# Graph message-passing layer with edge and node networks over 200000 edges

A Trainium2 kernel in raw Bass, and a series of changes to it. Each change is traced through the code, then its result is given.

The kernel walks the edges in 104 rounds of four steps, each step taking four scheduled tiles of 128 edges. Per step the sync engine loads indices and edge attributes, the GPSIMD engine gathers table rows into `ring` (in the first 98 rounds), and the PE forms the edge pre-activations in `pb[2]`, one-hot transposes in `oht_ps`, counts in `q` and destination sums in `pb[3]`. The scalar engine applies Relu and evacuates the transposes, and the vector engine builds one-hots two steps ahead, turns the counts into scatter positions and adds the sums into `acc`. Finished edge records are scattered to `records` in DRAM and read back by window for the source sums, after which the node network runs. Semaphores that count steps, v = `i * R + r + 1`, order the engines, and each DMA adds 16 to its semaphore.

## The inputs

The reference program's inputs, by name, type and shape:

~~~text
x: float32 [12500, 32]
src: int32 [200000]
dst: int32 [200000]
edge_attr_16: float32 [200000, 16]
L0_gnn_Wf1: float32 [80, 64]
L0_gnn_bf1: float32 [64]
L0_gnn_Wf2: float32 [64, 64]
L0_gnn_bf2: float32 [64]
L0_gnn_Wn1: float32 [64, 64]
L0_gnn_bn1: float32 [64]
L0_gnn_Wn2: float32 [64, 32]
L0_gnn_bn2: float32 [32]
~~~

## The kernel

This version passes the check below. Parts that the changes do not touch are left out, as marked.

~~~python
from contextlib import ExitStack
import concourse.bass as bass
from concourse import mybir
P = 128
F32 = mybir.dt.float32
BF16 = mybir.dt.bfloat16
I32 = mybir.dt.int32
U32 = mybir.dt.uint32
ALU = mybir.AluOpType
ACT = mybir.ActivationFunctionType
AX = mybir.AxisListType.X
N, D, E, EA, HID = 12500, 32, 200000, 16, 64
NB = -(-N // P)
U = 4
R = 4
NBP = -(-(NB + 1) // (2 * U)) * 2 * U
NG = NBP // U
W = U * R
NI = -(-(-(-E // P) + NB) // W)
J = NI * W
EP = (-(-E // P) + W) * P
NP, NC = 125, E // 125
REC = HID + 3
ACC = HID + 1
FAR = 32768
BIG = float(1 << 22)
JC = J // 4
DA, DB, HC = 13, 8, 800
EA_PARTS = 8
H3 = 3 * D
SW = 4
TW = -(-(-(-E // P)) // W)
RING = 16
RG = 8 * W
NTW = TW
# ... lines 36 to 38 left out
    def __init__(self, eng, sem, tick=None):
        self.eng, self.sem, self.n, self.base, self.tick = eng, sem, 0, 0, tick
    def link(self, ins):
        self.n += 1
        ins.then_inc(self.sem, 1)
        return self.n
    def wait(self, mark=None):
        self.eng.wait_ge(self.sem, self.base + (self.n if mark is None else mark))
        if self.tick is not None:
            self.eng.sem_inc(self.tick, 1)
    def step(self, ins):
        self.link(ins)
        self.wait()
def bcast(ap, n):
    return ap.unsqueeze(2).broadcast_to([ap.shape[0], ap.shape[1], n])
def bcast_mid(ap, n):
    return ap.unsqueeze(1).broadcast_to([ap.shape[0], n, ap.shape[1]])
def build(nc, x, sd, ea, w12_in, w3_in, wf2e_in, wn1_in, bn1_in, wn2_in, bn2_in, out):
    with ExitStack() as ctx:
        def sb(name, shape, dt=F32):
            return ctx.enter_context(nc.sbuf_tensor(name, shape, dt))
        def sem(name):
            return ctx.enter_context(nc.semaphore(name))
        def sems(name, n):
            return [sem(f"{name}{i}") for i in range(n)]
        def dram(name, shape, dt=F32):
            return nc.dram_tensor(name, shape, dt).ap()
# ... lines 66 to 107 left out
        LN_ = NBP * D
# ... lines 109 to 129 left out
        A_, B_ = DA * HC // 2, DB * HC // 2
# ... lines 131 to 178 left out
        ohs = sb("ohs", [P, 2, U, NB], BF16)
        prod = sb("prod", [P, U, NB])
        pos = sb("pos", [P, R, U], I32)
        q_row = sb("q_row", [P, 2, NB])
        oht = sb("oht", [P, 2, U, P])
        oht_h = oht[:, 0, :, :].rearrange("p u n -> p (u n)").bitcast(BF16).rearrange("p (k u n) -> p k u n", k=2, u=U)
        cmb_all = sb("cmb", [P, R, U, P])
        cmb = cmb_all[0:H3 + 1 + EA, :, :, :]
        t2s = cmb_all[:, 0:2, :, :]
        before_b = ohd_h[:, :, :, :].rearrange("p k u n -> p (k u n)").bitcast(F32)
        hs, hT = (before_b[:, m * 2 * P:(m + 1) * 2 * P].rearrange("p (k n) -> p k n", k=2) for m in range(2))
        rf = sb("rf", [P, U, ACC])
        junk_d = ohd[:, :, :, :].rearrange("p k u n -> p (k u n)")[:, 0:NC // 2].bitcast(BF16)
        ge = oht[:, :, :, :].rearrange("p k u n -> p (k u n)")[0:NB, 0:J // 2].bitcast(BF16)
        s_oh = [ohd[:, 0, :, :], ohd[:, 1, :, :], oht[:, 0, :, :], oht[:, 1, :, :]]
        src_row = sb("src_row", [P, SW, W])
        didx = sb("didx", [P, SW, W, 2], I32)
        h2g = ring_flat[:, LN_:LN_ + RING * W * D].rearrange("p (t f) -> p t f", f=D)
        assert LN_ + RING * W * D <= RG * P
# ... lines 198 to 213 left out
        pb = [ctx.enter_context(nc.psum_tensor(f"bank{i}", [P, 512], F32)) for i in range(8)]
# ... lines 215 to 230 left out
        first_in, lt_ready, row_ps, row_ready, rows_in = sem("first_in"), sem("lt_ready"), sem("row_ps"), sem("row_ready"), sem("rows_in")
        start_ready = sem("start_ready")
        n_ready, tiles_ready, tend_ready = sem("n_ready"), sem("tiles_ready"), sem("tend_ready")
        ge_ready, sched_ps, sched_read, sched_done = sem("ge_ready"), sem("sched_ps"), sem("sched_read"), sem("sched_done")
        viol_ready, viol_in, flag_ready = sem("viol_ready"), sem("viol_in"), sem("flag_ready")
        fb_ld, fb_sc = sem("fb_ld"), sems("fb_sc", EA // 2 + 1)
        ld_sd, ld_ea, gat, sct = sems("ld_sd", R), sems("ld_ea", R), sems("gat", R), sems("sct", R)
        ohd_ready, ohs_ready, tp_ready, oht_ready = sem("ohd_ready"), sem("ohs_ready"), sem("tp_ready"), sem("oht_ready")
        q_ready, q_read, pos_ready = sem("q_ready"), sem("q_read"), sem("pos_ready")
        pre_ready, relu_ready, sum_ready, acc_done = sem("pre_ready"), sem("relu_ready"), sem("sum_ready"), sem("acc_done")
        pool_tick, act_tick, pe_tick, dve_tick = sem("pool_tick"), sem("act_tick"), sem("pe_tick"), sem("dve_tick")
        dve_d = sem("dve_d")
        ld_srec = sems("ld_srec", SW)
        src_row_copied = sem("src_row_copied")
        src_rows_ready, phot_ready = sem("src_rows_ready"), sem("phot_ready")
        pair_ready, soh_ready, ssum_ready, dve_s = sem("pair_ready"), sem("soh_ready"), sem("ssum_ready"), sem("dve_s")
        accs_ready, accT_ps, accT_ready = sem("accs_ready"), sem("accT_ps"), sem("accT_ready")
        wf2T_ps, wf2T_ready, wflow_ps, wflow_ready = sem("wf2T_ps"), sem("wf2T_ready"), sem("wflow_ps"), sem("wflow_ready")
        node_ps, node_ready = sem("node_ps"), sem("node_ready")
# ... lines 250 to 258 left out
        N_FULL = N // P
        N_TAIL = N - N_FULL * P
        def four(eng, row, j0, top):
            return nc.values_load_multi_w_load_instructions(
                row[0:1, bass.ds(j0, U)], engines=[eng.engine], min_val=0, max_val=top,
                skip_runtime_bounds_check_because="the schedule clamps it to this range")[1]
        def window_of(eng, row, j0, top):
            return nc.values_load_multi_w_load_instructions(
                row[0:1, bass.ds(j0, W)], engines=[eng.engine], min_val=0, max_val=top,
                skip_runtime_bounds_check_because="the schedule clamps it to this range")[1]
        def rounds(eng, body):
            body(0, True, False)
            with eng.Fori(1, NI - 1) as i:
                body(i, False, False)
            body(NI - 1, False, True)
        def rounds_of(eng, n, body):
            body(0, True, False)
            with eng.Fori(1, n - 1) as i:
                body(i, False, False)
            body(n - 1, False, True)
        def span(eng, a, b, body):
            if b - a == 1:
                body(a, False, False)
            else:
                with eng.Fori(a, b) as i:
                    body(i, False, False)
        def ea_part(c):
            n = EP // EA_PARTS
            return tuple(t[:, c * n:(c + 1) * n].rearrange("f (a e) -> f a e", e=n // 16) for t in (by_d_ea, ea))
        @block.sync
        def _(sp):
# ... lines 290 to 292 left out
            for to, of in ((w12[:, :, :].rearrange("p u c -> p (u c)"), w12_in), (w3[:, :], w3_in), (wf2e[:, :], wf2e_in), (wn1[:, :], wn1_in),
                           (bn1c[:, :], bn1_in), (wn2[:, :, :].rearrange("p k f -> p (k f)"), wn2_in), (bn2r[:, :], bn2_in)):
                sp.dma_start(to, of).then_inc(w_in, 16)
            sp.dma_start(by_d_sd.rearrange("(p c) f -> p (c f)", p=EP // P), sd.rearrange("(p c) f -> p (c f)", p=EP // P)).then_inc(by_d_copied, 16)
            def store_t2(i, first, last):
                for k in range(2):
                    sp.wait_ge(t2s_ready, i * 2 + k + 1)
                    sp.dma_start(t2_rows[bass.ds((i * 2 + k) * (U * P), U * P), :].rearrange("(u p) f -> p u f", p=P),
                                 t2s[:, k, :, :]).then_inc(t2_written[k], 16)
            rounds_of(sp, NG // 2, store_t2)
            sp.wait_ge(sched_done, 1)
            sp.wait_ge(rearranged, 1)
            sp.wait_ge(by_d_copied, 16)
            sp.wait_ge(ea_first, 16)
            def load_sources(i, m):
                sp.dma_start(sidx[:, m, :, :], by_d_sd[bass.ds(i * (W * P), W * P), :].rearrange("(t p) k -> p t k", p=P)).then_inc(ld_nat[m], 16)
            def load_edges(i, m, first, sources):
                if sources:
                    load_sources(i + 1, (m + 1) % 8)
                for r in range(R):
                    at = four(sp, e0[1], i * W + r * U, EP - W * P)
                    if not first:
                        sp.wait_ge(relu_ready, i * R + r + 1 - R)
                    for u in range(U):
                        sp.dma_start(rec_i[:, r, u, :], by_d_sd[bass.ds(at[u], P), :]).then_inc(ld_sd[r], 16)
                    for u in range(U):
                        sp.dma_start(cmb[H3 + 1:H3 + 1 + EA, r, u, :], by_d_ea[:, bass.ds(at[u], P)]).then_inc(ld_ea[r], 16)
            load_sources(0, 0)
            for k in range(2):
                sp.wait_ge(t2_written[k], 16 * (NG // 2))
            for m in range(8):
                load_edges(m, m, m == 0, True)
            sp.wait_ge(ea_copied, 16 * (EA_PARTS - 1))
            sp.dma_start(records[E:EP - W * P, :], tail_rec[0:EP - W * P - E, :]).then_inc(tail_written, 16)
            sp.dma_start(records[EP - W * P:EP, :].rearrange("(t p) f -> p t f", p=P), bcast_mid(tail_rec[:, :], W)).then_inc(tail_written, 16)
            with sp.Fori(1, NTW // 8) as s:
                for m in range(8):
                    load_edges(s * 8 + m, m, False, True)
            for m in range(8):
                load_edges(NTW // 8 * 8 + m, m, False, m < NTW % 8 - 1)
            sp.wait_ge(sched_done, 2)
            for r in range(R):
                sp.wait_ge(sct[r], 16 * U * NI)
            sp.wait_ge(tail_written, 32)
            def load_records(i, first, last):
                for w in range(SW):
                    at = nc.values_load_multi_w_load_instructions(
                        window[0:1, bass.ds(i * SW + w, 1)], engines=[sp.engine], min_val=0, max_val=EP - W * P,
                        skip_runtime_bounds_check_because="the schedule clamps it to this range")[1][0]
                    if not first:
                        sp.wait_ge(ssum_ready, (i * SW + w + 1) * R - SW * R)
                    sp.dma_start(srec[w], records[bass.ds(at, W * P), :].rearrange("(t p) c -> p t c", p=P)).then_inc(ld_srec[w], 16)
            rounds_of(sp, NI // SW, load_records)
            sp.wait_ge(h2_ready, 1)
            sp.dma_start(h2_rows.rearrange("(b p) f -> p b f", p=P), h[:, :, :]).then_inc(h2_written, 16)
            def load_dst(i, first, windows=SW):
                for w in range(windows):
                    if not first:
                        sp.wait_ge(gh[w], 16 * W * i)
                    sp.dma_start(didx[:, w, :, :], records[bass.ds((i * SW + w) * (W * P), W * P), HID + 1:REC].bitcast(I32)
                                 .rearrange("(t p) c -> p t c", p=P)).then_inc(ld_didx[w], 16)
# ... lines 354 to 364 left out
        FB_STEPS = 15
        def rearrange_edges(pool):
# ... lines 367 to 395 left out
            def prefix_rows(p):
                c = Chain(pool, fb_own3, pool_tick)
                c.base = p
                c.step(nc.gpsimd.tensor_tensor(fb_pT[:, bass.ds(p + 1, 1)], fb_pT[:, bass.ds(p, 1)], fb_cT[:, bass.ds(p, 1)], ALU.add))
# ... lines 400 to 403 left out
            def prefix_blocks(b):
                c = Chain(pool, fb_own4, pool_tick)
                c.base = b
                c.step(nc.gpsimd.tensor_tensor(fb_brow[:, bass.ds(b + 1, 1)], fb_brow[:, bass.ds(b, 1)], fb_trow[:, bass.ds(b, 1)], ALU.add))
# ... lines 408 to 417 left out
            def column(c):
                own = Chain(pool, fb_own, pool_tick)
                own.base = c * FB_STEPS + fixed
                pool.dma_start(fb_sd[:, :], sd_cols[:, bass.ds(c, 1), :].rearrange("p a k -> p (a k)")).then_inc(fb_ld, 16)
                pool.dma_start(fb_ea[:, :], ea_cols[:, :, bass.ds(c, 1)].rearrange("p f a -> p (f a)")).then_inc(fb_ld, 16)
                pool.wait_ge(fb_ld, 32 * (c + 1))
                pool.sem_inc(pool_tick, 1)
# ... lines 425 to 437 left out
                nc.gpsimd.indirect_dma_start(
                    out=by_d_sd, out_offset=bass.IndirectOffsetOnAxis(ap=fb_posi[:, :].bitcast(U32), axis=0),
                    in_=fb_sd[:, :], in_offset=None, bounds_check=last_row, oob_is_err=False).then_inc(fb_sc[EA // 2], 16)
                for f in range(EA):
                    nc.gpsimd.indirect_dma_start(
                        out=ea_flat, out_offset=bass.IndirectOffsetOnAxis(ap=fb_epos[:, f:f + 1].bitcast(U32), axis=0),
                        in_=fb_ea[:, f:f + 1], in_offset=None, bounds_check=last_at, oob_is_err=False).then_inc(fb_sc[f // 2], 16)
                for f in range(EA // 2):
                    pool.wait_ge(fb_sc[f], 32 * (c + 1))
# ... lines 447 to 452 left out
        def _(pool):
# ... lines 454 to 468 left out
            nc.gpsimd.iota(pick_i[:, :, :], [[-8, DA], [0, DB]], base=0, channel_multiplier=1)
            nc.gpsimd.memset(rf[:, :, HID:ACC], 1.0)
            own.wait(own.link(nc.gpsimd.iota(thr_col[:, :], [[0, 1]], base=0, channel_multiplier=P, allow_small_or_imprecise_dtypes=True)))
            for m, op in ((before, ALU.is_gt), (upto, ALU.is_ge), (ident, ALU.is_equal), (ident_h, ALU.is_equal), (before_h, ALU.is_gt)):
                ins = nc.gpsimd.affine_select(out=m[:, :], in_=ones[:, :], compare_op=op, fill=0.0, base=0,
                                              pattern=[[1, P]], channel_multiplier=-1)
            ins.then_inc(consts, 1)
            pool.wait_ge(viol_ready, 1)
            pool.dma_start(viol_row[:, :], viol[:, 2:3]).then_inc(viol_in, 16)
            pool.wait_ge(by_d_copied, 16)
            pool.wait_ge(flag_ready, 1)
            unsorted_edges = pool.value_load(flag[0:1, 0:1], min_val=0, max_val=1 << 20)
            with pool.If(unsorted_edges > 0):
                pool.wait_ge(ea_first, 16)
                pool.wait_ge(ea_copied, 16 * (EA_PARTS - 1))
                with nc.allow_non_contiguous_dma(reason="small"):
                    rearrange_edges(pool)
            with pool.Else():
                pool.sem_inc(pool_tick, 1)
            nc.gpsimd.memset(rec[:, :, :, HID:HID + 1], 1.0).then_inc(rearranged, 1)
            with nc.allow_non_contiguous_dma(reason="one index of each row"):
                pool.dma_start(first_i[:, :], by_d_sd[0:E, :].rearrange("(p c) k -> p c k", p=NP)[:, 0, 1:2]).then_inc(first_in, 16)
            pool.wait_ge(row_ready, 1)
            nc.gpsimd.indirect_dma_start(
                out=rows, out_offset=None, in_=by_d_sd[0:E, :].rearrange("(p c) k -> p (c k)", p=NP),
                in_offset=bass.IndirectOffsetOnAxis(ap=row_i[:, :].bitcast(U32), axis=0)).then_inc(rows_in, 16)
            for k in range(2):
                pool.wait_ge(t2_written[k], 16 * (NG // 2))
            pool.wait_ge(rearranged, 1)
            nc.gpsimd.memset(cmb[H3:H3 + 1, :, :, :], 1.0).then_inc(ones_set, 1)
            pool.wait_ge(gs_ready, 1)
            pool.wait_ge(lo_ready, 1)
            end = pool.to_reg(E - 1)
            def gather_t2(s, m, r):
# ... lines 503 to 505 left out
                for u in range(U):
                    nc.gpsimd.indirect_dma_start(
                        out=ring[:, m * W + r * U + u, :], out_offset=None, in_=t2_rows,
                        in_offset=bass.IndirectOffsetOnAxis(ap=sidx[:, m, r * U + u, 0:1].bitcast(U32), axis=0)).then_inc(gat[r], 16)
            def scatter_records(i, r):
                pool.wait_ge(pos_ready, i * R + r + 1)
                pool.sem_inc(pool_tick, 1)
                pool.wait_ge(relu_ready, i * R + r + 1)
                pool.sem_inc(pool_tick, 1)
                for u in range(U):
                    nc.gpsimd.indirect_dma_start(
                        out=records, out_offset=bass.IndirectOffsetOnAxis(ap=pos[:, r, u:u + 1].bitcast(U32), axis=0),
                        in_=rec[:, r, u, :], in_offset=None, bounds_check=end, oob_is_err=False).then_inc(sct[r], 16)
            def edges(s, gathers):
                for m in range(8):
                    for r in range(R):
                        m2, r2 = m + (r + 2) // R, (r + 2) % R
                        if m2 < gathers:
                            gather_t2(s + m2 // 8, m2 % 8, r2)
                        scatter_records(s * 8 + m, r)
            gather_t2(0, 0, 0)
            gather_t2(0, 0, 1)
# ... lines 528 to 530 left out
            edges(NTW // 8, NTW % 8)
            pool.wait_ge(pre_ready, NI * R)
            pool.wait_ge(sum_ready, NI * R)
            def src_one_hots(i, first, last):
                for w in range(SW):
                    pool.wait_ge(src_rows_ready, i * SW + w + 1)
                    pool.sem_inc(pool_tick, 1)
                    nc.gpsimd.tensor_copy(src_row[:, w, :], pairs[:, bass.ds((i * SW + w) * W, W), 0]).then_inc(src_row_copied, 1)
                    pool.wait_ge(src_row_copied, i * SW + w + 1)
                    pool.sem_inc(pool_tick, 1)
# ... lines 541 to 551 left out
            def gather_h2(i, first, windows=RING):
                for w in range(windows):
# ... lines 554 to 559 left out
                    for t in range(W):
                        nc.gpsimd.indirect_dma_start(
                            out=h2g[:, w * W + t, :], out_offset=None, in_=h2_rows,
                            in_offset=bass.IndirectOffsetOnAxis(ap=didx[:, k, t, 1:2].bitcast(U32), axis=0)).then_inc(gh[k], 16)
            gather_h2(0, True)
            with pool.Fori(1, TW // RING) as i:
# ... lines 566 to 568 left out
        def _(act):
            act.wait_ge(x_in, 16)
            for c in range(EA_PARTS):
                to, of = ea_part(c)
                act.dma_start(to, of).then_inc(ea_first if c == 0 else ea_copied, 16)
            act.wait_ge(wf2T_ps, 1)
            nc.scalar.activation(wf2T[:, :], pb[6][0:HID, 0:ACC], ACT.Copy).then_inc(wf2T_ready, 1)
# ... lines 576 to 582 left out
            def stage_h(i, k, first):
                if not first:
                    act.wait_ge(hsT_ready, i * 2 + k - 1)
                    act.sem_inc(act_tick, 1)
                nc.scalar.activation(hs[:, k, :].rearrange("p (u f) -> p u f", u=U), h[:, bass.ds((i * 2 + k) * U, U), :], ACT.Copy).then_inc(hs_ready, 1)
            def tables(i, first, last):
                for k in range(2):
                    act.wait_ge(hsT_ready, i * 2 + k + 1)
# ... lines 591 to 612 left out
            def transposed(i, r):
                v = i * R + r + 1
                act.wait_ge(tp_ready, v)
                nc.scalar.activation(oht_h[:, r % 2, :, :].rearrange("p u n -> p (u n)"), oht_ps, ACT.Copy).then_inc(oht_ready, 1)
            def expanded(i, r):
                v = i * R + r + 1
                act.wait_ge(hd_ps, v)
                act.sem_inc(act_tick, 1)
                nc.scalar.activation(cmb[0:H3, r, :, :].rearrange("p u n -> p (u n)"), pb[1][0:H3, :], ACT.Copy).then_inc(cmb_ready, 1)
                act.wait_ge(ohd_ready, v)
                act.sem_inc(act_tick, 1)
                nc.scalar.activation(ohd[:, r % 2, :, :], ohd_h[:, r % 2, :, :], ACT.Copy).then_inc(ohd32_ready, 1)
            def hidden(i, r, first):
                v = i * R + r + 1
                act.wait_ge(pre_ready, v)
                pre = pb[2][:, :].rearrange("p (u c) -> p u c", u=U)
                if not (first and r == 0):
                    act.wait_ge(sum_ready, v - 1)
                nc.scalar.activation(rf[:, :, 0:HID], pre[:, :, 0:HID], ACT.Relu)
                if not first:
                    act.wait_ge(sct[r], 16 * U * i)
                    act.sem_inc(act_tick, 1)
                nc.scalar.copy(rec[:, r, :, HID + 1:REC].bitcast(I32), rec_i[:, r, :, :])
                nc.scalar.activation(rec[:, r, :, 0:HID], pre[:, :, HID:P], ACT.Relu).then_inc(relu_ready, 1)
            def edges(i, first, last):
                for r in range(R):
                    hidden(i, r, first)
                    if r < R - 1:
                        transposed(i, r + 1)
                        expanded(i, r + 1)
                    elif not last:
                        transposed(i + 1, 0)
                        expanded(i + 1, 0)
            transposed(0, 0)
            expanded(0, 0)
            rounds(act, edges)
            def record_indices(i, first, last):
                for w in range(SW):
                    act.wait_ge(ld_srec[w], 16 * (i + 1))
                    act.sem_inc(act_tick, 1)
                    for r in range(R):
                        j0 = (i * SW + w) * W + r * U
                        at = four(act, e0[0], j0, W - 1)
                        for u in range(U):
                            ins = nc.scalar.copy(pairs[:, bass.ds(j0 + u, 1), :].rearrange("p a k -> p (a k)"),
                                                 srec[w][:, bass.ds(at[u], 1), HID + 1:REC].bitcast(I32).rearrange("p a k -> p (a k)"))
                        ins.then_inc(pair_ready, 1)
            rounds_of(act, NI // SW, record_indices)
            def nodes(i, first, last):
                for k in range(2):
                    act.wait_ge(accT_ps, i * 2 + k + 1)
                    nc.scalar.activation(accT[:, k, :], pb[k][0:ACC, :], ACT.Copy).then_inc(accT_ready, 1)
                act.wait_ge(node_ps, i + 1)
                nc.scalar.activation(nodeT, pb[2][:, :], ACT.Relu, bias=bn1c[:, :]).then_inc(node_ready, 1)
# ... lines 667 to 670 left out
        def _(pe):
            def histogram(m):
                pe.wait_ge(hot_ready, m + 1)
                for g in range(HC // 8):
                    ins = nc.tensor.matmul(pb[7][0:DA * 8, 0:DB * 8], hot_a[m][:, g, :, :].rearrange("p a k -> p (a k)"), hot_b[m][:, :, g * 8:(g + 1) * 8],
                                           start=m == 0 and g == 0, stop=m == 1 and g == HC // 8 - 1)
                ins.then_inc(hist_ps, 1)
            pe.wait_ge(consts, 1)
            pe.wait_ge(w_in, 16 * N_W)
            nc.tensor.transpose(pb[6][0:HID, 0:ACC], wf2e[:, :], ident[0:ACC, 0:ACC]).then_inc(wf2T_ps, 1)
            pe.wait_ge(wf2T_ready, 1)
            nc.tensor.matmul(pb[6][0:ACC, 0:HID], wf2T[:, :], wn1[:, :], start=True, stop=True).then_inc(wflow_ps, 1)
            pe.wait_ge(wflow_ready, 1)
            def transpose_h(i, k):
                pe.wait_ge(hs_ready, i * 2 + k + 1)
                nc.tensor.transpose(pb[k][:, 0:P], hs[:, k, :], ident[:, :]).then_inc(hsT_ready, 1)
            def tables(i, first, last):
                for k in range(2):
                    if not first:
# ... lines 690 to 698 left out
            def tile_counts(k):
                n = 1 - k
                pe.wait_ge(tiles_ready, n + 1)
                nc.tensor.matmul(pb[7][0:NB, 482:483], upto[0:NB, 0:NB], tile_col[:, 3:4], start=True, stop=True).then_inc(tend_ready, 1)
            def schedule(k, c):
                n = 1 - k
# ... lines 705 to 710 left out
                nc.tensor.matmul(pb[6][:, 0:JC], c128[:, :], cols, start=True, stop=True)
                nc.tensor.matmul(pb[7][0:1, HCOL:HCOL + JC], slack_h[:, k:k + 1], cols, start=True, stop=True).then_inc(sched_ps, 1)
            transpose_h(0, 0)
            transpose_h(0, 1)
# ... lines 715 to 719 left out
            pe.wait_ge(lt_ready, 1)
            nc.tensor.matmul(pb[7][0:NB + 1, 484:485], lt[:, :], ones[0:NP, 0:1], start=True, stop=True).then_inc(row_ps, 1)
            span(pe, 6, 9, tables)
            pe.wait_ge(start_ready, 1)
            nc.tensor.matmul(pb[7][0:NB, 481:482], ident[0:NB + 1, 1:NB + 1], start_col[:, :], start=True, stop=True).then_inc(n_ready, 1)
            tables(9, False, False)
            tile_counts(1)
# ... lines 727 to 738 left out
            nc.tensor.matmul(pb[7][0:NB, 480:481], before[0:NB, 0:NB], ncol[:, :], start=True, stop=True)
            nc.tensor.matmul(pb[7][0:NB, 481:482], upto[0:NB, 0:NB], ncol[:, :], start=True, stop=True).then_inc(n_ready, 1)
            tile_counts(0)
            for c in range(J // JC):
# ... lines 743 to 745 left out
            def transposes(i, r):
                v = i * R + r + 1
                pe.wait_ge(ohd_ready, v)
                pe.sem_inc(pe_tick, 1)
                for u in range(U):
                    ins = nc.tensor.transpose(oht_ps[:, u * P:(u + 1) * P], ohd_h[:, r % 2, u, :], ident_h[:, :])
                ins.then_inc(tp_ready, 1)
            def expand(i, r, very_first=False):
                v = i * R + r + 1
                at = four(pe, blk[1], i * W + r * U, NB)
                if not very_first:
                    pe.wait_ge(cmb_ready, v - 1)
                    pe.sem_inc(pe_tick, 1)
                pe.wait_ge(oht_ready, v)
                pe.sem_inc(pe_tick, 1)
                for u in range(U):
                    ins = nc.tensor.matmul(pb[1][0:H3, u * P:(u + 1) * P], h3[:, bass.ds(at[u], 1), :].rearrange("p a c -> p (a c)"), oht_h[:, r % 2, u, :],
                                           start=True, stop=True)
                ins.then_inc(hd_ps, 1)
            def hidden(i, r, gathered):
                v = i * R + r + 1
                at = four(pe, gs_row, i * W + r * U, RG - 1)
                if gathered:
                    pe.wait_ge(gat[r], 16 * U * (i + 1))
                    pe.sem_inc(pe_tick, 1)
                pe.wait_ge(ld_ea[r], 16 * U * (i + 1))
                pe.sem_inc(pe_tick, 1)
                pe.wait_ge(cmb_ready, v)
                pe.sem_inc(pe_tick, 1)
                for u in range(U):
                    p = pb[2][:, u * P:(u + 1) * P]
                    nc.tensor.matmul(p, ident[:, :], ring[:, bass.ds(at[u], 1), :].rearrange("p a c -> p (a c)"), start=True, stop=False)
                    ins = nc.tensor.matmul(p, cmb[:, r, u, :], w3[:, :], start=False, stop=True)
                ins.then_inc(pre_ready, 1)
            def counts(i, r, first):
                v = i * R + r + 1
                o = ohs[:, r % 2, :, :]
                if not (first and r == 0):
                    pe.wait_ge(q_read, v - 1)
                    pe.sem_inc(pe_tick, 1)
                pe.wait_ge(ohs_ready, v)
                nc.tensor.matmul(q[:, 0:U, :], before_h[:, :], o, start=True, stop=False)
                nc.tensor.matmul(q[:, U, :], ones_h[:, :], o[:, 0, :], start=False, stop=False)
                nc.tensor.matmul(q[:, 1:U, :], ones_h[:, :], bcast_mid(o[:, 0, :], U - 1), start=False, stop=False)
                for c in range(1, U):
                    ins = nc.tensor.matmul(q[:, c + 1:U + 1, :], ones_h[:, :], bcast_mid(o[:, c, :], U - c), start=False, stop=c == U - 1)
                ins.then_inc(q_ready, 1)
            def sums(i, r, first):
                v = i * R + r + 1
                if not (first and r == 0):
                    pe.wait_ge(acc_done, v - 1)
                    pe.sem_inc(pe_tick, 1)
                pe.wait_ge(relu_ready, v)
                pe.sem_inc(pe_tick, 1)
                pe.wait_ge(ohd32_ready, v)
                for u in range(U):
                    ins = nc.tensor.matmul(pb[3][:, u * ACC:(u + 1) * ACC], ohd[:, r % 2, u, :], rf[:, u, :], start=True, stop=True)
                ins.then_inc(sum_ready, 1)
            def edges(i, first, last, gathered=True):
                for r in range(R):
                    hidden(i, r, gathered)
                    if r < R - 1:
                        transposes(i, r + 1)
                    elif not last:
                        transposes(i + 1, 0)
                    if r < R - 1:
                        expand(i, r + 1)
                    elif not last:
                        expand(i + 1, 0)
                    sums(i, r, first)
                    counts(i, r, first)
            pe.wait_ge(ones_set, 1)
            transposes(0, 0)
            expand(0, 0, True)
            edges(0, True, False)
            with pe.Fori(1, NTW) as i:
                edges(i, False, False)
            with pe.Fori(NTW, NI - 1) as i:
                edges(i, False, False, False)
            edges(NI - 1, False, True, False)
            def sum_records(i, first, last):
                for w in range(SW):
                    at = window_of(pe, e0[0], (i * SW + w) * W, W - 1)
                    for r in range(R):
                        v = (i * SW + w) * R + r + 1
                        pe.wait_ge(soh_ready, v)
                        pe.sem_inc(pe_tick, 1)
                        pe.wait_ge(phot_ready, v)
                        pe.sem_inc(pe_tick, 1)
                        for u in range(U):
                            ins = nc.tensor.matmul(s_bank[r][:, u * ACC:(u + 1) * ACC], s_oh[r][:, u, :],
                                                   srec[w][:, bass.ds(at[r * U + u], 1), 0:ACC].rearrange("p a c -> p (a c)"), start=True, stop=True)
                        ins.then_inc(ssum_ready, 1)
            pe.wait_ge(relu_ready, NI * R)
            pe.wait_ge(acc_done, NI * R)
            rounds_of(pe, NI // SW, sum_records)
            nc.tensor.matmul(pb[7][:, 0:D], ones[0:1, :], bn2r[:, :], start=True, stop=True).then_inc(b1_ready, 1)
            def transpose_sums(i, k, first):
                if not first:
# ... lines 845 to 849 left out
                ins.then_inc(accT_ps, 1)
            def nodes(i, first, last):
                if not first:
                    pe.wait_ge(node_ready, i)
# ... lines 854 to 894 left out
        def _(dve):
            own = Chain(dve, dve_own)
            def centre(links, src, cols, lnt):
                mean = stat[:, 0, cols]
                links.step(nc.vector.reduce_sum(mean, src[:, cols, :], axis=AX))
                links.step(nc.vector.tensor_scalar(mean, mean, 1.0 / D, None, ALU.mult))
                links.step(nc.vector.tensor_tensor(h[:, cols, :], src[:, cols, :], bcast(mean, D), ALU.subtract))
                links.step(nc.vector.tensor_tensor(lnt[:, cols, :], h[:, cols, :], h[:, cols, :], ALU.mult))
                links.step(nc.vector.reduce_sum(stat[:, 1, cols], lnt[:, cols, :], axis=AX))
            def scale_relu(var_sem, std_sem):
                nc.vector.tensor_scalar(stat[:, 1, :], stat[:, 1, :], 1.0 / D, 1e-5, ALU.mult, ALU.add).then_inc(var_sem, 1)
                dve.wait_ge(std_sem, 1)
                own.step(nc.vector.reciprocal(stat[:, 0, :], stat[:, 1, :]))
                own.step(nc.vector.tensor_tensor(h[:, :, :], h[:, :, :], bcast(stat[:, 0, :], D), ALU.mult))
                return nc.vector.tensor_scalar(h[:, :, :], h[:, :, :], 0.0, None, ALU.max)
# ... lines 910 to 934 left out
            def digit_one_hots(m):
                cols = slice(m * HC, (m + 1) * HC)
                for a in range(DA):
                    nc.vector.tensor_scalar(hot_a[m][:, :, a, :], digits[:, 0, cols].rearrange("p (g k) -> p g k", k=8), float(a), None, ALU.is_equal)
                for b in range(DB):
                    ins = nc.vector.tensor_scalar(hot_b[m][:, b, :], digits[:, 1, cols], float(b), None, ALU.is_equal)
                ins.then_inc(hot_ready, 1)
# ... lines 942 to 1019 left out
            def small_of(r):
                return [small[:, r % 2, m, :] for m in range(7)]
            def dst_row(i, r):
                dloc = small_of(r)[0]
                dve.wait_ge(ld_sd[r], 16 * U * (i + 1))
                floats = chain.link(nc.vector.tensor_copy(sdf[:, r % 2, :, :], rec_i[:, r, :, :]))
                blocks = chain.link(nc.vector.tensor_scalar(sblk[:, r % 2, :], rec_i[:, r, :, 0], 7, None, ALU.arith_shift_right))
                chain.wait(floats)
                row = chain.link(nc.vector.tensor_tensor(dloc, sdf[:, r % 2, :, 1], base_row[1][:, bass.ds(i * W + r * U, U)], ALU.subtract))
                return row
            def dst_one_hot(r, row):
                dloc, clamp, valid, key, off, skey, _ = small_of(r)
                chain.wait(row)
                for u in range(U):
                    ins = nc.vector.tensor_scalar(ohd_h[:, r % 2, u, :], iota_h[:, :], dloc[:, u:u + 1], None, ALU.is_equal)
                ins.then_inc(ohd_ready, 1)
                clamped = chain.link(nc.vector.tensor_scalar(clamp, dloc, 0.0, float(P - 1), ALU.max, ALU.min))
                chain.link(nc.vector.tensor_scalar(skey, sblk[:, r % 2, :], 1.0, None, ALU.add))
                return clamped
            def src_one_hot(r, clamped):
                dloc, clamp, valid, key, off, skey, _ = small_of(r)
                chain.wait(clamped)
                chain.step(nc.vector.tensor_tensor(valid, clamp, dloc, ALU.is_equal))
                keyed = chain.link(nc.vector.tensor_tensor(key, skey, valid, ALU.mult))
                chain.link(nc.vector.tensor_scalar(off, valid, -BIG, BIG, ALU.mult, ALU.add))
                chain.wait(keyed)
                nc.vector.tensor_tensor(ohs[:, r % 2, :, :], bcast_mid(iota_blk1[:, :], U), bcast(key, NB), ALU.is_equal).then_inc(ohs_ready, 1)
            def add_step(dst, at, src, width, u):
                to = dst[:, bass.ds(at[u], 1), :].rearrange("p a c -> p (a c)")
                return nc.vector.tensor_tensor(to, to, src[:, u * width:(u + 1) * width], ALU.add)
            def positions(i, r, first):
                v = i * R + r + 1
                off, p = small_of(r)[4], small_of(r)[6]
                if not first:
                    dve.wait_ge(sct[r], 16 * U * i)
                    dve.sem_inc(dve_tick, 1)
                dve.wait_ge(q_ready, v)
                placed = chain.link(nc.vector.tensor_tensor(prod[:, :, :], q[:, 0:U, :], bcast_mid(q_row[:, r % 2, :], U), ALU.add))
                nc.vector.tensor_tensor(q_row[:, (r + 1) % 2, :], q_row[:, r % 2, :], q[:, U, :], ALU.add).then_inc(q_read, 1)
                chain.wait(placed)
                chain.link(nc.vector.tensor_tensor(prod[:, :, :], prod[:, :, :], ohs[:, r % 2, :, :], ALU.mult))
                chain.wait()
                chain.step(nc.vector.reduce_sum(p, prod[:, :, :], axis=AX))
                nc.vector.tensor_tensor(pos[:, r, :], p, off, ALU.add).then_inc(pos_ready, 1)
            def add_and_prepare(i, r, first, ahead):
                v = i * R + r + 1
                at = four(dve, blk[1], i * W + r * U, NB)
                if not (first and r == 0):
                    dve.wait_ge(acc_done, v - 1)
                    dve.sem_inc(dve_tick, 1)
                dve.wait_ge(sum_ready, v)
                added = chain.link(add_step(acc, at, pb[3], ACC, 0))
                row = dst_row(*ahead) if ahead else None
                chain.wait(added)
                added = chain.link(add_step(acc, at, pb[3], ACC, 1))
                clamped = dst_one_hot(ahead[1], row) if ahead else None
                chain.wait(added)
                added = chain.link(add_step(acc, at, pb[3], ACC, 2))
                if ahead:
                    src_one_hot(ahead[1], clamped)
                chain.wait(added)
                add_step(acc, at, pb[3], ACC, 3).then_inc(acc_done, 1)
            assert U == 4
            per = R * (8 + 3 + 3)
            def edges(i, first, last):
                chain.n, chain.base = FRONT, i * per
                for r in range(R):
                    positions(i, r, first)
                    ahead = (i, r + 2) if r < R - 2 else None if last else (i + 1, r + 2 - R)
                    add_and_prepare(i, r, first, ahead)
                assert last or chain.n == FRONT + per, (chain.n, FRONT, per)
            for r in range(2):
                src_one_hot(r, dst_one_hot(r, dst_row(0, r)))
            FRONT = chain.n
            assert FRONT == 16
            rounds(dve, edges)
            schain = Chain(dve, dve_s)
            dve.wait_ge(pre_ready, NI * R)
            AHEAD = R - 1
            def src_rows(i, w):
                cols = bass.ds((i * SW + w) * W, W)
                dve.wait_ge(pair_ready, (i * SW + w + 1) * R)
                dve.sem_inc(dve_tick, 1)
                return schain.link(nc.vector.tensor_tensor(pairs[:, cols, 0], pairs[:, cols, 0], base_row[0][:, cols], ALU.subtract))
            def src_row_one_hot(i, w, r, u):
                col = bass.ds((i * SW + w) * W + r * U + u, 1)
                ins = nc.vector.tensor_scalar(s_oh[r][:, u, :], iota128[:, :], pairs[:, col, 0], None, ALU.is_equal)
                if u == DVE_HOT[-1]:
                    ins.then_inc(soh_ready, 1)
            def records_summed(i, first, last):
                schain.n = 0
                added = None
# ... lines 1112 to 1146 left out
            def stage_sums(i, k, first):
                if not first:
                    dve.wait_ge(accT_ps, i * 2 + k - 1)
                    dve.sem_inc(dve_tick, 1)
                nc.vector.tensor_copy(accs[:, k, :, :], acc[:, bass.ds((i * 2 + k) * U, U), :]).then_inc(accs_ready, 1)
            for k in range(2):
                stage_sums(0, k, True)
# ... lines 1154 to 1157 left out
            def centre_x1(i):
                nchain.n, nchain.base = 0, i * 5
                dve.wait_ge(x1_done, (i + 1) * 2)
                dve.sem_inc(dve_tick, 1)
                centre(nchain, xs, bass.ds(i * 2 * U, 2 * U), lnt)
                assert nchain.n == 5
# ... lines 1164 to 1179 left out
            def neighbour_one_hot(i, w, r, u):
                col = bass.ds((i * SW + w) * W + r * U + u, 1)
                ins = nc.vector.tensor_tensor(s_oh[r][:, u, :], iota128[:, :], pairs[:, col, 0].broadcast_to([P, P]), ALU.is_equal)
                if u == U - 1:
                    ins.then_inc(noh_ready, 1)
# ... lines 1185 to 1207 left out
N_W = 7
HCOL = 64
DVE_HOT, POOL_HOT = (0, 2), (1, 3)
def kernel(**inputs):
# ... lines 1212 to 1237 left out
    for name, a in laid.items():
        a = np.ascontiguousarray(a)
        arrays[f"in_{name}"] = a
        args.append(nc.dram_tensor(f"in_{name}", a.shape, mybir.dt.from_np(a.dtype), kind="ExternalInput").ap())
    args.append(nc.dram_tensor("out_x", (N, D), F32, kind="ExternalOutput").ap())
# ... lines 1243 to 1246 left out
~~~

## The check

Each version is built for the chip and then run in the instruction-level simulator with its race detector on. The run must end, and the outputs must be finite and agree with the reference within bounds. A version can fail by a data race (a PSUM bank conflict among them), a semaphore race, a deadlock, NaN or inf, wrong values, a read of memory that it has not written, or a refusal by the build. The simulator fills memory that was never written with NaN and refuses most reads of bytes that still belong to an earlier tile.

## Change 1, to the kernel above

~~~diff
--- before.py
+++ after.py
@@ -515,7 +515,7 @@
                 for u in range(U):
                     nc.gpsimd.indirect_dma_start(
                         out=records, out_offset=bass.IndirectOffsetOnAxis(ap=pos[:, r, u:u + 1].bitcast(U32), axis=0),
-                        in_=rec[:, r, u, :], in_offset=None, bounds_check=end, oob_is_err=False).then_inc(sct[r], 16)
+                        in_=rec[:, r, u, :], in_offset=None, bounds_check=end, oob_is_err=False, compute_op=ALU.add).then_inc(sct[r], 16)
             def edges(s, gathers):
                 for m in range(8):
                     for r in range(R):
@@ -808,12 +808,12 @@
                         transposes(i, r + 1)
                     elif not last:
                         transposes(i + 1, 0)
+                    counts(i, r, first)
                     if r < R - 1:
                         expand(i, r + 1)
                     elif not last:
                         expand(i + 1, 0)
                     sums(i, r, first)
-                    counts(i, r, first)
             pe.wait_ge(ones_set, 1)
             transposes(0, 0)
             expand(0, 0, True)
~~~

The change makes the record scatter into `records` add to its destination through `compute_op=ALU.add`, and issues `counts` ahead of `expand` and `sums` on the PE. Two things are to be checked: whether each row of `records` the scatter reaches holds written zeros before the add, and whether the `q_read` and `ohs_ready` waits in `counts` can be met before that step's `expand` and `sums` are issued.

`scatter_records` sends `rec[:, r, u, :]` to the rows of `records` that `pos` names, and `end = pool.to_reg(E - 1)` admits rows 0 to 199999. The two `tail_rec` stores start at row `E`, so they cover rows 200000 to 202111 and none of the scatter's rows. Before its DMAs the scatter waits only for `pos_ready` and `relu_ready`, raised by a vector and a scalar compute instruction; neither counts a write into `records`. A plain copy needs no earlier contents. With `compute_op=ALU.add` each DMA first reads its destination row, which is still unwritten, and NaN plus a record is NaN in all 67 columns.

`counts` at step v waits for `q_read` v - 1, which follows the `counts` issued one step earlier, and for `ohs_ready` v, raised in `add_and_prepare` of step v - 2 or before the loop. Neither needs this step's `expand` or `sums`, so the move holds.

The scatters therefore all run, and `load_records` reads windows of 2048 rows, in which every row below `E` holds only NaN.

Verdict: it produces NaN or inf.

Result: the version produced NaN or inf.

~~~text
NonfiniteError: records has 137216 nan elements, 100%
~~~

## Change 2, to the kernel above

~~~diff
--- before.py
+++ after.py
@@ -185,6 +185,7 @@
         cmb_all = sb("cmb", [P, R, U, P])
         cmb = cmb_all[0:H3 + 1 + EA, :, :, :]
         t2s = cmb_all[:, 0:2, :, :]
+        whole = oht[:, 1, :, :]
         before_b = ohd_h[:, :, :, :].rearrange("p k u n -> p (k u n)").bitcast(F32)
         hs, hT = (before_b[:, m * 2 * P:(m + 1) * 2 * P].rearrange("p (k n) -> p k n", k=2) for m in range(2))
         rf = sb("rf", [P, U, ACC])
@@ -237,6 +238,7 @@
         ld_sd, ld_ea, gat, sct = sems("ld_sd", R), sems("ld_ea", R), sems("gat", R), sems("sct", R)
         ohd_ready, ohs_ready, tp_ready, oht_ready = sem("ohd_ready"), sem("ohs_ready"), sem("tp_ready"), sem("oht_ready")
         q_ready, q_read, pos_ready = sem("q_ready"), sem("q_read"), sem("pos_ready")
+        whole_ready = sem("whole_ready")
         pre_ready, relu_ready, sum_ready, acc_done = sem("pre_ready"), sem("relu_ready"), sem("sum_ready"), sem("acc_done")
         pool_tick, act_tick, pe_tick, dve_tick = sem("pool_tick"), sem("act_tick"), sem("pe_tick"), sem("dve_tick")
         dve_d = sem("dve_d")
@@ -624,8 +626,9 @@
                 nc.scalar.activation(ohd[:, r % 2, :, :], ohd_h[:, r % 2, :, :], ACT.Copy).then_inc(ohd32_ready, 1)
             def hidden(i, r, first):
                 v = i * R + r + 1
-                act.wait_ge(pre_ready, v)
-                pre = pb[2][:, :].rearrange("p (u c) -> p u c", u=U)
+                act.wait_ge(whole_ready, v)
+                act.sem_inc(act_tick, 1)
+                pre = whole
                 if not (first and r == 0):
                     act.wait_ge(sum_ready, v - 1)
                 nc.scalar.activation(rf[:, :, 0:HID], pre[:, :, 0:HID], ACT.Relu)
@@ -762,20 +765,17 @@
                     ins = nc.tensor.matmul(pb[1][0:H3, u * P:(u + 1) * P], h3[:, bass.ds(at[u], 1), :].rearrange("p a c -> p (a c)"), oht_h[:, r % 2, u, :],
                                            start=True, stop=True)
                 ins.then_inc(hd_ps, 1)
-            def hidden(i, r, gathered):
+            def hidden(i, r, very_first):
                 v = i * R + r + 1
-                at = four(pe, gs_row, i * W + r * U, RG - 1)
-                if gathered:
-                    pe.wait_ge(gat[r], 16 * U * (i + 1))
-                    pe.sem_inc(pe_tick, 1)
                 pe.wait_ge(ld_ea[r], 16 * U * (i + 1))
                 pe.sem_inc(pe_tick, 1)
                 pe.wait_ge(cmb_ready, v)
                 pe.sem_inc(pe_tick, 1)
+                if not very_first:
+                    pe.wait_ge(whole_ready, v - 1)
+                    pe.sem_inc(pe_tick, 1)
                 for u in range(U):
-                    p = pb[2][:, u * P:(u + 1) * P]
-                    nc.tensor.matmul(p, ident[:, :], ring[:, bass.ds(at[u], 1), :].rearrange("p a c -> p (a c)"), start=True, stop=False)
-                    ins = nc.tensor.matmul(p, cmb[:, r, u, :], w3[:, :], start=False, stop=True)
+                    ins = nc.tensor.matmul(pb[2][:, u * P:(u + 1) * P], cmb[:, r, u, :], w3[:, :], start=True, stop=True)
                 ins.then_inc(pre_ready, 1)
             def counts(i, r, first):
                 v = i * R + r + 1
@@ -805,18 +805,19 @@
                 for r in range(R):
                     hidden(i, r, gathered)
                     if r < R - 1:
-                        transposes(i, r + 1)
-                    elif not last:
-                        transposes(i + 1, 0)
-                    if r < R - 1:
                         expand(i, r + 1)
                     elif not last:
                         expand(i + 1, 0)
+                    counts(i, r, first)
                     sums(i, r, first)
-                    counts(i, r, first)
+                    if r < R - 2:
+                        transposes(i, r + 2)
+                    elif not last:
+                        transposes(i + 1, r + 2 - R)
             pe.wait_ge(ones_set, 1)
             transposes(0, 0)
             expand(0, 0, True)
+            transposes(0, 1)
             edges(0, True, False)
             with pe.Fori(1, NTW) as i:
                 edges(i, False, False)
@@ -1061,6 +1062,19 @@
                 chain.wait()
                 chain.step(nc.vector.reduce_sum(p, prod[:, :, :], axis=AX))
                 nc.vector.tensor_tensor(pos[:, r, :], p, off, ALU.add).then_inc(pos_ready, 1)
+            def add_t2(i, r, first, gathered):
+                v = i * R + r + 1
+                at = four(dve, gs_row, i * W + r * U, RG - 1)
+                if gathered:
+                    dve.wait_ge(gat[r], 16 * U * (i + 1))
+                    dve.sem_inc(dve_tick, 1)
+                if not (first and r == 0):
+                    dve.wait_ge(relu_ready, v - 1)
+                    dve.sem_inc(dve_tick, 1)
+                dve.wait_ge(pre_ready, v)
+                for u in range(U):
+                    ins = nc.vector.tensor_tensor(whole[:, u, :], pb[2][:, u * P:(u + 1) * P], ring[:, bass.ds(at[u], 1), :].rearrange("p a c -> p (a c)"), ALU.add)
+                ins.then_inc(whole_ready, 1)
             def add_and_prepare(i, r, first, ahead):
                 v = i * R + r + 1
                 at = four(dve, blk[1], i * W + r * U, NB)
@@ -1081,9 +1095,10 @@
                 add_step(acc, at, pb[3], ACC, 3).then_inc(acc_done, 1)
             assert U == 4
             per = R * (8 + 3 + 3)
-            def edges(i, first, last):
+            def edges(i, first, last, gathered=True):
                 chain.n, chain.base = FRONT, i * per
                 for r in range(R):
+                    add_t2(i, r, first, gathered)
                     positions(i, r, first)
                     ahead = (i, r + 2) if r < R - 2 else None if last else (i + 1, r + 2 - R)
                     add_and_prepare(i, r, first, ahead)
@@ -1092,7 +1107,12 @@
                 src_one_hot(r, dst_one_hot(r, dst_row(0, r)))
             FRONT = chain.n
             assert FRONT == 16
-            rounds(dve, edges)
+            edges(0, True, False)
+            with dve.Fori(1, NTW) as i:
+                edges(i, False, False)
+            with dve.Fori(NTW, NI - 1) as i:
+                edges(i, False, False, False)
+            edges(NI - 1, False, True, False)
             schain = Chain(dve, dve_s)
             dve.wait_ge(pre_ready, NI * R)
             AHEAD = R - 1
~~~

The change moves the addition of the gathered `ring` rows from a PE matmul to `add_t2` on the vector engine, which writes `whole`, and reorders the PE's `transposes` and `counts`. Two things are to be checked: whether `gather_t2` overwrites `ring` slots only after `add_t2` has read them, and whether `hidden`, given `gathered` as `very_first`, rewrites `pb[2]` only after `add_t2` has read it.

`add_t2` of step v reads four slots of the 128-slot `ring` and raises `whole_ready` v, which the scalar engine's `hidden` needs before `relu_ready` v. The gather for step v + 2 is issued after `scatter_records` of step v - 1 has waited for `relu_ready` v - 1, so every `add_t2` up to v - 1 is over. That gather replaces tiles 128 older, and a read at step v or later would have to trail its tile by at least 117 entries. The schedule's lines are left out, but if its `J` = 1664 entries take the 1563 tiles in order, a read trails by at most 101; the PE's reads in the kernel above, which had likewise ended up to v - 1 by `relu_ready` v - 1, rested on the same bound.

`gathered` is true in rounds 0 to 97, so `hidden` skips its `whole_ready` wait there. Ahead of it on the PE stands `sums` of step v - 1, which waits for `relu_ready` v - 1 and so for the `add_t2` that read `pb[2]`. In later rounds the explicit wait asks for a value already reached. `whole` is rewritten by `add_t2` of step v after its wait for `relu_ready` v - 1, when the scalar engine has read it.

`transposes` for step v + 2 needs `ohd_ready` from `add_and_prepare` of step v, whose `sums` is already issued; `expand` of step v + 1 has waited until `oht_ps` was copied out.

Verdict: it passes the check.

Result: the version passed the check.

## Change 3, on top of change 2

~~~diff
--- before.py
+++ after.py
@@ -801,29 +801,26 @@
                 for u in range(U):
                     ins = nc.tensor.matmul(pb[3][:, u * ACC:(u + 1) * ACC], ohd[:, r % 2, u, :], rf[:, u, :], start=True, stop=True)
                 ins.then_inc(sum_ready, 1)
-            def edges(i, first, last, gathered=True):
+            def edges(i, first, last):
                 for r in range(R):
-                    hidden(i, r, gathered)
+                    hidden(i, r, first and r == 0)
+                    if r < R - 1:
+                        transposes(i, r + 1)
+                    elif not last:
+                        transposes(i + 1, 0)
+                    counts(i, r, first)
                     if r < R - 1:
                         expand(i, r + 1)
                     elif not last:
                         expand(i + 1, 0)
-                    counts(i, r, first)
                     sums(i, r, first)
-                    if r < R - 2:
-                        transposes(i, r + 2)
-                    elif not last:
-                        transposes(i + 1, r + 2 - R)
             pe.wait_ge(ones_set, 1)
             transposes(0, 0)
             expand(0, 0, True)
-            transposes(0, 1)
             edges(0, True, False)
-            with pe.Fori(1, NTW) as i:
+            with pe.Fori(1, NI - 1) as i:
                 edges(i, False, False)
-            with pe.Fori(NTW, NI - 1) as i:
-                edges(i, False, False, False)
-            edges(NI - 1, False, True, False)
+            edges(NI - 1, False, True)
             def sum_records(i, first, last):
                 for w in range(SW):
                     at = window_of(pe, e0[0], (i * SW + w) * W, W - 1)
~~~

The change passes `first and r == 0` to the PE's `hidden`, merges its two middle loops, and issues `transposes` one step ahead, before `counts`. Two things are to be checked: whether `ohd_ready` reaches the value `transposes` needs without that step's `sums`, and whether each `whole_ready` wait in `hidden` can be met and keeps `pb[2]` intact until `add_t2` has read it.

`transposes` for step v + 1 waits for `ohd_ready` v + 1. The vector engine raises it twice before its rounds, which serves steps 1 and 2. After that, `ahead` lies two steps on, so `add_and_prepare` of step v - 1 raises v + 1 once `sum_ready` v - 1 is there, and that `sums` belongs to the preceding step on the PE. The earlier `expand` of step v waited for `oht_ready` v, so `oht_ps` has been copied out. `counts` needs `q_read` v - 1, after the previous `counts`, and `ohs_ready` v, from step v - 2.

`first and r == 0` drops the `whole_ready` wait at step 1 only, before any `add_t2`. Elsewhere `hidden` waits for v - 1. That `add_t2` needs `pre_ready` v - 1, from the preceding `hidden`, `relu_ready` v - 2, already awaited by `sums` of v - 2, and a gather that follows the scatter of step v - 4. The count rises with the last of its four additions, so `pb[2]` has been read.

The merged loop runs 102 rounds, which with the first and last makes `NI` = 104.

Verdict: it passes the check.

Result: the version passed the check.
